# A change to a kernel

A Trainium2 kernel in raw Bass. Each change is traced through the code before it is run; then its result is given, and at the end why.

## The inputs

From the reference program:

~~~python
kernel_name = 'mk_decoder_postln_d1_seqx_r8_e1b203'
~~~

The reference program's inputs, by name, type and shape:

~~~text
x: float32 [1, 1024, 128]
ctx_1024: float32 [1, 6404, 128]
mask_SxS2_ik0: int32 [1024, 6404]
L0_attn_Wq: float32 [128, 128]
L0_attn_bq: float32 [128]
L0_attn_Wk: float32 [128, 8]
L0_attn_bk: float32 [8]
L0_attn_Wv: float32 [128, 8]
L0_attn_bv: float32 [8]
L0_attn_Wo: float32 [128, 128]
L0_attn_bo: float32 [128]
L0_xattn_Wq: float32 [128, 128]
L0_xattn_bq: float32 [128]
L0_xattn_Wk: float32 [128, 128]
L0_xattn_bk: float32 [128]
L0_xattn_Wv: float32 [128, 128]
L0_xattn_bv: float32 [128]
L0_xattn_Wo: float32 [128, 128]
L0_xattn_bo: float32 [128]
L0_ffn_router_w: float32 [8, 128]
L0_ffn_router_b: float32 [8]
L0_ffn_expert_w: float32 [8, 128, 128]
L0_ffn_expert_b: float32 [8, 128]
~~~

## The kernel

This version passes the check below. Parts that the changes do not touch are left out, as marked.

~~~python
from contextlib import ExitStack
from functools import partial
import concourse.bass as bass
from concourse import mybir
F32 = mybir.dt.float32
BF16 = mybir.dt.bfloat16
I32 = mybir.dt.int32
U8 = mybir.dt.uint8
ALU = mybir.AluOpType
ACT = mybir.ActivationFunctionType
AX = mybir.AxisListType
ds = bass.ds
P = 128
D = 128
Q = 1024
QT = Q // P
HEADS = 16
DH = D // HEADS
GH = 2
NG = HEADS // GH
KEYS = 6404
PAIR = 256
NP = -(-KEYS // PAIR)
KPAD = NP * PAIR
FRONT = KPAD - KEYS
NB = KPAD // P
SELF_PAIRS = Q // PAIR
MIN_PAIRS = 3
SPLIT = 3
SROWS = SPLIT * SPLIT * DH
PEN = SROWS
MAXROW = SROWS + 1
KR = MAXROW + SPLIT
CH = GH * PAIR // P
NBANK = GH * QT * PAIR // 512
E = 8
EPS = 1e-5
SCALE = float(DH) ** -0.5
PENALTY = -(2.0 ** 100)
VW = DH + 1
def decoder_layer(nc, t, out):
    ctx = ExitStack()
    with ctx:
        def sb(name, shape, dt=F32):
            return ctx.enter_context(nc.sbuf_tensor(name, shape, dt))
        def ps(name, shape):
            return ctx.enter_context(nc.psum_tensor(name, shape, F32))
        def sem(name):
            return ctx.enter_context(nc.semaphore(name))
        def dram(name, shape, dt):
            return nc.dram_tensor(name, shape, dt, kind="Internal").ap()
# ... lines 52 to 67 left out
        Kx = sb("Kx", [P, 3, GH, KPAD], BF16)
        prob = sb("prob", [P, CH, Q])
        Vs = sb("Vs", [P, Q // P, VW])
        Vx = sb("Vx", [P, NB, HEADS, VW])
        vst = sb("vst", [P, 2, GH, VW])
        real = sb("real", [P, NB])
        ctxs = sb("ctxs", [P, PAIR])
# ... lines 75 to 85 left out
        mxp = sb("mxp", [GH * QT, SPLIT, P], BF16)
        osb = sb("osb", [P, 512])
        rden = sb("rden", [P, 4, 2 * GH])
        attn = sb("attn", [P, QT, D])
# ... lines 90 to 105 left out
        coefT = sb("coefT", [E, P])
        qf, qr = prob[:, 0, :], prob[:, 1, :]
        qp = prob[:, 2:4, :].bitcast(BF16)[:, :, :].rearrange("p a q -> p (a q)")[:, 0:SPLIT * Q] \
            .rearrange("p (a q) -> p a q", a=SPLIT)
        aT = prob[:, 0, :]
        kp8 = [m_[0:DH, h * 4:h * 4 + 4, :].rearrange("p a b -> p (a b)") for m_, h in ((grow, 0), (grow, 1), (gcol, 0))]
        kf8 = gint[0:DH, 0:4, :].rearrange("p a b -> p (a b)").bitcast(F32)
# ... lines 113 to 123 left out
        ST = [ps(f"ST{n}", [P, Q]) for n in range(2)]
        SR = [ps(f"SR{n}", [P, 512]) for n in range(2)]
        O = ps("O", [P, 512])
        M = ps("M", [P, 512])
# ... lines 128 to 139 left out
        def S(name):
            return sems[name]
        block = ctx.enter_context(nc.Block())
        def kstack(a, g, rows, hh, start, size):
            if a == "s":
                return Kself[0:rows, ds(start, size)]
            return Kx[0:rows, g % 3, hh, ds(start, size)]
        def loop(eng, start, end):
            if isinstance(end, int):
                yield from range(start, end)
            else:
                with eng.Fori(start, end) as i:
                    yield i
        def at(eng, value):
            return value if isinstance(value, int) else eng.snap(value)
        def wait_count(eng, semaphore, value):
            eng.wait_ge(semaphore, value)
            eng.sem_inc(S("passed"), 1)
        def pe_attention(pe, a, n, n1, general):
            rows_r = SROWS if a == "s" else SROWS + 1
            def row_bank(g, U, i, j):
                pe.wait_ge(S(a + "_row_free"), U * NBANK + (j + 1))
                hh = j // (NBANK // GH)
                for r in range(2):
                    qt = 2 * (j % (NBANK // GH)) + r
                    o = SR[j % 2][:, r * PAIR:(r + 1) * PAIR]
                    mm = nc.tensor.matmul(o, Qs[0:rows_r, GH * g + hh, qt * P:(qt + 1) * P],
                                          kstack(a, g, rows_r, hh, i * PAIR, PAIR),
                                          start=True, stop=not general, skip_group_check=True)
                    if general:
                        mm = nc.tensor.matmul(o, penI[:, :], grow[:, qt, :], start=False, stop=True,
                                              skip_group_check=True)
                mm.then_inc(S(a + "_row_ready"), 1)
            def row_begin(U):
                if general:
                    pe.wait_ge(S("grow_ready"), U + 1)
            def row_end():
                if general:
                    pe.drain().then_inc(S("grow_free"), 1)
            def column(g, T, i, c):
                b, hh = c // GH, c % GH
                pe.wait_ge(S(a + "_exp"), T * CH + (c + 1))
                if general and c == 0:
                    pe.wait_ge(S("gcol_ready"), T + 1)
                for half in range(2):
                    mm = nc.tensor.matmul(ST[c % 2][:, half * 512:(half + 1) * 512],
                                          kstack(a, g, KR, hh, i * PAIR + b * P, P),
                                          Qs[0:KR, GH * g + hh, half * 512:(half + 1) * 512],
                                          start=True, stop=not general, skip_group_check=True)
                    if general:
                        for qt in range(4 * half, 4 * half + 4):
                            mm = nc.tensor.matmul(ST[c % 2][:, qt * P:(qt + 1) * P],
                                                  gcol[:, qt, b * P:(b + 1) * P], penI[:, :],
                                                  start=False, stop=(qt % 4 == 3),
                                                  skip_group_check=True)
                mm.then_inc(S(a + "_col_ready"), 1)
                if general and c == CH - 1:
                    pe.drain().then_inc(S("gcol_free"), 1)
            def values(T, i, b, back=0):
                pe.wait_ge(S(a + "_exp"), T * CH + (GH * b + GH + 2 - CH * back))
                if a == "x":
                    pe.wait_ge(S("v_staged"), T * 2 + (b + 1 - 2 * back))
                for hh in range(GH):
                    for half in range(2):
                        r = 32 * (2 * hh + half)
                        v = Vs[:, 2 * i + b, :] if a == "s" else vst[:, b, hh, :]
                        mm = nc.tensor.matmul(O[r:r + VW, :], v,
                                              prob[:, GH * b + hh, half * 512:(half + 1) * 512],
                                              start=False, stop=False, skip_group_check=True)
                mm.then_inc(S(a + "_pv"), 1)
            def clear_o(g):
                if g:
                    pe.wait_ge(S(a + "_o_copied"), g)
                nc.tensor.matmul(O[:, :], zrow[:, 0:P], zrow[:, :], start=True, stop=False,
                                 skip_group_check=True)
            def max_turn(g):
                pe.wait_ge(S(a + "_mx"), n1 * (g + 1))
                if g >= 2:
                    pe.wait_ge(S(a + "_normed"), g - 1)
                nc.tensor.transpose(M[0:GH * QT, 0:P], mx[:, g % 2, :], ident[:, :]) \
                    .then_inc(S(a + "_mx_turned"), 1)
            def o_turn(g):
                pe.wait_ge(S(a + "_o_copied"), g + 1)
                pe.wait_ge(S(a + "_mx_copied"), min(g + 2, NG))
                for t_ in range(4):
                    mm = nc.tensor.transpose(M[:, t_ * P:(t_ + 1) * P], osb[:, t_ * P:(t_ + 1) * P],
                                             ident[:, :])
                mm.then_inc(S(a + "_o_turned"), 1)
            def loaded(g):
                if a == "x":
                    pe.wait_ge(S(f"kx_in{g % 3}"), n * (4 * 16 * (g // 3 + 1)))
            loaded(0)
            row_begin(0)
            for j in range(NBANK):
                row_bank(0, 0, 0, j)
            row_end()
            for i in loop(pe, 1, n):
                row_begin(i)
                for j in range(NBANK):
                    row_bank(0, i, i, j)
                row_end()
            loaded(1)
            row_begin(n)
            for j in range(NBANK):
                row_bank(1, n, 0, j)
                if j == 1:
                    max_turn(0)
            row_end()
            for g in range(NG):
                rows = g + 1 < NG
                T0 = at(pe, n * g)
                pe.wait_ge(S(f"{a}_max_in{g % 2}"), 16 * SPLIT * (g // 2 + 1))
                U0 = at(pe, T0 + n + 1)
                if rows:
                    row_begin(U0)
                column(g, T0, 0, 0)
                if rows:
                    row_bank(g + 1, U0, 1, 0), row_bank(g + 1, U0, 1, 1)
                column(g, T0, 0, 1)
                if rows:
                    row_bank(g + 1, U0, 1, 2), row_bank(g + 1, U0, 1, 3)
                column(g, T0, 0, 2)
                clear_o(g)
                if rows:
                    row_bank(g + 1, U0, 1, 4), row_bank(g + 1, U0, 1, 5)
                if g:
                    o_turn(g - 1)
                column(g, T0, 0, 3)
                if rows:
                    row_bank(g + 1, U0, 1, 6), row_bank(g + 1, U0, 1, 7)
                    row_end()
                values(T0, 0, 0)
                for i in loop(pe, 1, n1):
                    T = at(pe, T0 + i)
                    U = at(pe, T + n + 1)
                    if rows:
                        row_begin(U)
                    column(g, T, i, 0)
                    if rows:
                        row_bank(g + 1, U, i + 1, 0), row_bank(g + 1, U, i + 1, 1)
                    column(g, T, i, 1)
                    if rows:
                        row_bank(g + 1, U, i + 1, 2), row_bank(g + 1, U, i + 1, 3)
                    values(T, i - 1 if a == "s" else None, 1, back=1)
                    column(g, T, i, 2)
                    if rows:
                        row_bank(g + 1, U, i + 1, 4), row_bank(g + 1, U, i + 1, 5)
                    column(g, T, i, 3)
                    if rows:
                        row_bank(g + 1, U, i + 1, 6), row_bank(g + 1, U, i + 1, 7)
                        row_end()
                    values(T, i, 0)
                more = g + 2 < NG
                T = at(pe, T0 + n1)
                U = at(pe, T + n + 1)
                if more:
                    loaded(g + 2)
                    row_begin(U)
                column(g, T, n1, 0)
                if more:
                    row_bank(g + 2, U, 0, 0), row_bank(g + 2, U, 0, 1)
                column(g, T, n1, 1)
                if rows:
                    max_turn(g + 1)
                values(T, n1 - 1 if a == "s" else None, 1, back=1)
                column(g, T, n1, 2)
                if more:
                    row_bank(g + 2, U, 0, 2), row_bank(g + 2, U, 0, 3)
                column(g, T, n1, 3)
                if more:
                    row_bank(g + 2, U, 0, 4), row_bank(g + 2, U, 0, 5)
                values(T, n1, 0)
                if more:
                    row_bank(g + 2, U, 0, 6), row_bank(g + 2, U, 0, 7)
                    row_end()
                values(T, n1, 1)
            o_turn(NG - 1)
        def act_attention(act, a, n):
            with act.Fori(0, n * NG) as T:
                for c in range(CH):
                    act.wait_ge(S(a + "_col_ready"), T * CH + (c + 1))
                    if c % GH == 0:
                        act.wait_ge(S(a + "_pv"), T * 2 + (c // GH + 1))
                    nc.scalar.activation(prob[:, c, :], ST[c % 2][:, :], ACT.Exp).then_inc(S(a + "_exp"), 1)
        def dve_attention(dve, a, n, n1):
            parts = [0]
            def row_max(g, U, j, first):
                dve.wait_ge(S(a + "_row_ready"), U * NBANK + (j + 1))
                o = mx[:, g % 2, 2 * j:2 * j + 2] if first else mxt[:, 2 * j:2 * j + 2]
                nc.vector.tensor_reduce(o, SR[j % 2][:, :].rearrange("p (r k) -> p r k", r=2), AX.X,
                                        ALU.max).then_inc(S(a + "_row_free"), 1)
            def row_later(g, U, updates):
                for j in range(NBANK):
                    row_max(g, U, j, False)
                dve.wait_ge(S(a + "_row_free"), U * NBANK + (NBANK + 2))
                nc.vector.tensor_tensor(mx[:, g % 2, :], mx[:, g % 2, :], mxt[:, :], ALU.max) \
                    .then_inc(S(a + "_mx"), 1)
                (dve.wait_ge if a == "s" else partial(wait_count, dve))(S(a + "_mx"), updates)
            def split_max(g):
                def chain(ins):
                    parts[0] += 1
                    ins.then_inc(S(a + "_mx_chain"), 1)
                    dve.wait_ge(S(a + "_mx_chain"), parts[0])
                dve.wait_ge(S(a + "_mx_turned"), g + 1)
                if g:
                    dve.wait_ge(S(f"{a}_max_in{(g - 1) % 2}"), 16 * SPLIT * ((g - 1) // 2 + 1))
                nc.vector.tensor_scalar(negm[:, :], M[0:GH * QT, 0:P], -1.0, None, ALU.mult) \
                    .then_inc(S(a + "_mx_copied"), 1)
                dve.wait_ge(S(a + "_mx_copied"), g + 1)
                chain(nc.vector.tensor_copy(mxp[:, 0, :], negm[:, :]))
                chain(nc.vector.tensor_tensor(negr[:, :], negm[:, :], mxp[:, 0, :], ALU.subtract))
                chain(nc.vector.tensor_copy(mxp[:, 1, :], negr[:, :]))
                chain(nc.vector.tensor_tensor(negm[:, :], negr[:, :], mxp[:, 1, :], ALU.subtract))
                nc.vector.tensor_copy(mxp[:, 2, :], negm[:, :]).then_inc(S(a + "_mx_parts"), 1)
                dve.wait_ge(S(a + "_mx_parts"), g + 1)
            def copy_o(g):
                dve.wait_ge(S(a + "_pv"), n * (2 * (g + 1)) + 2)
                nc.vector.tensor_copy(osb[:, :], O[:, :]).then_inc(S(a + "_o_copied"), 1)
            def normalise(g):
                dve.wait_ge(S(a + "_o_turned"), g + 1)
                o = M[:, :].rearrange("p (t h f r) -> p t h f r", t=4, h=GH, f=2)
                nc.vector.reciprocal(rden[:, :, :], M[:, :].rearrange("p (t s r) -> p t s r", t=4, s=4)
                                     [:, :, :, DH]).then_inc(S(a + "_rden"), 1)
                dve.wait_ge(S(a + "_rden"), g + 1)
                rd = rden[:, :, :].rearrange("p t (h f) -> p t h f", h=GH)
                for hh in range(GH):
                    for half in range(2):
                        h0 = (GH * g + hh) * DH
                        ins = nc.vector.tensor_tensor(
                            attn[:, 4 * half:4 * half + 4, h0:h0 + DH], o[:, :, hh, half, 0:DH],
                            rd[:, :, hh, half].unsqueeze(2).to_broadcast([P, 4, DH]), ALU.mult)
                ins.then_inc(S(a + "_normed"), 1)
            dve.sem_inc(S(a + "_row_free"), 2)
            for j in range(NBANK):
                row_max(0, 0, j, True)
            for i in loop(dve, 1, n):
                row_later(0, i, i)
            for j in range(NBANK):
                row_max(1, n, j, True)
                if j == 1:
                    split_max(0)
            for g in range(NG):
                T0 = at(dve, n * g)
                done = at(dve, n1 * (g + 1))
                if g:
                    copy_o(g - 1)
                if g + 1 < NG:
                    row_later(g + 1, at(dve, T0 + n + 1), done + 1)
                if g:
                    normalise(g - 1)
                if g + 1 < NG:
                    for i in loop(dve, 1, n1):
                        row_later(g + 1, at(dve, T0 + n + 1 + i), done + 1 + i)
                    U = at(dve, T0 + n + n)
                    for j in range(NBANK):
                        if g + 2 < NG:
                            row_max(g + 2, U, j, True)
                        if j == 1:
                            split_max(g + 1)
            copy_o(NG - 1)
            normalise(NG - 1)
        def sp_max_rows(sp, a, g):
            sp.wait_ge(S(a + "_mx_parts"), g + 1)
            for k in range(SPLIT):
                sp.dma_start(Qs[MAXROW + k:MAXROW + k + 1, GH * g:GH * (g + 1), :]
                             .rearrange("o h (t f) -> o (h t) f", f=P),
                             mxp[:, k, :]).then_inc(S(f"{a}_max_in{g % 2}"), 16)
        def split3(e, src, rest, parts, chain):
            chain(e.tensor_copy(parts[0], src))
            chain(e.tensor_tensor(rest, src, parts[0], ALU.subtract))
            chain(e.tensor_copy(parts[1], rest))
            chain(e.tensor_tensor(src, rest, parts[1], ALU.subtract))
            chain(e.tensor_copy(parts[2], src))
        def chainer(eng, name):
            n_ = [0]
            def chain(ins):
                n_[0] += 1
                ins.then_inc(S(name), 1)
                eng.wait_ge(S(name), n_[0])
            return chain
        @block.sync
        def _(sp):
            def load(dst, src, name):
                sp.dma_start(dst, src).then_inc(S(name), 16)
# ... lines 424 to 447 left out
            def stack_q(a):
                base = {"s": 0, "x": 1}[a]
                for k in range(SPLIT):
                    sp.wait_ge(S(a + "_q_parts"), 2 * k + 1)
                    load(qd[k], qp[:, k, :], "q_out")
                sp.wait_ge(S("q_out"), 48 * (base + 1))
                for k in range(SPLIT):
                    for b in range(SPLIT):
                        r = (k * SPLIT + b) * DH
                        load(Qs[r:r + DH, :, :], qd[k].rearrange("(h d) q -> d h q", d=DH), a + "_q_in")
# ... lines 458 to 462 left out
            for k in range(SPLIT):
                load(Kself[k * SPLIT * DH:(k + 1) * SPLIT * DH, :], ksd[:, :], "k_in")
            for g in range(NG):
                sp_max_rows(sp, "s", g)
            sp.wait_ge(S("steered"), 1)
# ... lines 468 to 470 left out
            load(tail[0, :].rearrange("(a b) -> a b", a=NB), penr[:, :], "krow")
            with sp.Fori(0, n) as i:
                p = sp.snap(nc.s_assert_within(p0 + i, 0, NP - 1))
                wait_count(sp, S("x_v_ready"), i)
# ... lines 475 to 482 left out
            def load_k(g):
                if g >= 3:
                    wait_count(sp, S("x_pv"), n * (2 * (g - 2)) + 2)
                with sp.Fori(0, n) as i:
                    p = sp.snap(nc.s_assert_within(p0 + i, 0, NP - 1))
                    for k in range(SPLIT):
# ... lines 489 to 496 left out
            for g in range(3):
                load_k(g)
            for g in range(NG):
                sp_max_rows(sp, "x", g)
                if g >= 1 and g + 2 < NG:
                    load_k(g + 2)
            sp.wait_ge(S("x_normed"), NG)
            load(bo[:, :], t["bo_x"].rearrange("(o f) -> o f", o=1).to_broadcast([P, D]), "bo2")
            load(we, t["we"].rearrange("d (e o) -> d e o", e=E), "bo2")
# ... lines 506 to 510 left out
        def _(pool):
# ... lines 512 to 527 left out
            split3(g_, kf8, kr8, [kp8[b] for b in range(SPLIT)], ch)
            half = KPAD // 4
            def load_mask(q):
                if q >= 2:
                    pool.wait_ge(S("mask_used"), 4 * (q - 1))
                pool.dma_start(maskI[q % 2], t["mask"][q * P:(q + 1) * P, :]).then_inc(S(f"mask_in{q % 2}"), 16)
            load_mask(0)
            load_mask(1)
            for q in range(QT):
                pool.wait_ge(S(f"mask_in{q % 2}"), 16 * (q // 2 + 1))
                dst = acc8 if q == 0 else dead8
                for c in range(4):
                    w = slice(c * half, (c + 1) * half)
                    g_.tensor_scalar(dst[:, w], maskI[q % 2][:, w], 0.0, None, ALU.is_equal) \
                        .then_inc(S("mask_used"), 1)
                pool.wait_ge(S("mask_used"), 4 * (q + 1))
# ... lines 544 to 559 left out
                def ch(ins):
                    k[0] += 1
                    ins.then_inc(S("x_k_parts"), 1)
                    wait_count(pool, S("x_k_parts"), c5 + k[0])
                split3(g_, kf[:, :], kr[:, :], [kp[:, b, :] for b in range(SPLIT)], ch)
            def stage_v(g, T, i, b):
                wait_count(pool, S("x_pv"), T * 2 + (b + 1))
                g_.tensor_copy(vst[:, b, :, :], Vx[:, ds(i * 2 + b, 1), GH * g:GH * (g + 1), :]
                               .rearrange("p o h d -> p (o h) d")).then_inc(S("v_staged"), 1)
            def gen_fetch(dst, view, U, i):
                wait_count(pool, S(view + "_free"), U + 1)
                pool.dma_start(gint[:, :, :], t["mask"].rearrange("(t p) k -> p t k", p=P)
                               [:, :, ds(i * PAIR, PAIR)]).then_inc(S(view + "_in"), 16)
                wait_count(pool, S(view + "_in"), U * 16 + 16)
                g_.tensor_scalar(dst[:, :, :], gint[:, :, :], 0.0, None, ALU.is_equal) \
                    .then_inc(S(view + "_ready"), 1)
                wait_count(pool, S(view + "_ready"), U + 1)
            def stream(gen):
                if gen:
# ... lines 579 to 582 left out
                    gen_fetch(grow, "grow", n, 0)
                def step(g, T, i, gr, ir):
                    if gen:
                        gen_fetch(gcol, "gcol", T, i)
                        if gr < NG:
                            gen_fetch(grow, "grow", pool.snap(T + n + 1), ir)
                    stage_v(g, T, i, 0)
                    stage_v(g, T, i, 1)
                for g in range(NG):
                    T0 = at(pool, n * g)
                    with pool.Fori(0, n1) as i:
                        step(g, pool.snap(T0 + i), i, g + 1, i + 1)
                    step(g, pool.snap(T0 + n1), n1, g + 2, 0)
            wait_count(pool, S("vx_made"), n * 4)
            with pool.If(general == 1):
                stream(True)
            with pool.Else():
                stream(False)
        def layer_norm(dve, a, chain):
            for q in range(QT):
                dve.wait_ge(S(a + "_res"), q + 1)
                chain(nc.vector.bn_stats(stat[:, q, :], x[:, q, :]))
                nc.vector.bn_aggr(mv[:, q, :], stat[:, q, :]).then_inc(S(a + "_var"), 1)
            dve.wait_ge(S(a + "_std"), 1)
            chain(nc.vector.reciprocal(rstd[:, :], rstd[:, :]))
        @block.vector
        def _(dve):
            v = nc.vector
            ch = chainer(dve, "dve_chain")
            v.memset(Kself[64:96, :], 1.0).then_inc(S("cst"), 1)
            v.memset(Qs[64:96, :, :], 1.0).then_inc(S("cst"), 1)
            v.memset(Vs[:, :, :], 1.0).then_inc(S("vs_ones"), 1)
            def scaled_q(a, bq):
                dve.wait_ge(S(a + "_q_ready"), 1)
                dve.wait_ge(S("in_x" if a == "s" else "in_w"), 16 * (7 if a == "s" else 14))
                ch(v.tensor_scalar(qf, ST[0][:, :], bq[:, 0:1], SCALE, ALU.add, ALU.mult))
                n_ = [0]
                def c2(ins):
                    n_[0] += 1
                    ins.then_inc(S(a + "_q_parts"), 1)
                    dve.wait_ge(S(a + "_q_parts"), n_[0])
                split3(v, qf, qr, [qp[:, b, :] for b in range(SPLIT)], c2)
            dve.wait_ge(S("s_k_ready"), 1)
            v.tensor_scalar(kf8, ST[1][0:DH, :], bk_s[:, 0:1], None, ALU.add).then_inc(S("s_k_ev"), 1)
            scaled_q("s", bq_s)
            dve.wait_ge(S("s_v_ready"), 1)
            dve.wait_ge(S("vs_ones"), 1)
            v.tensor_tensor(Vs[:, :, 0:DH], M[:, 0:QT * DH].rearrange("p (b d) -> p b d", d=DH),
                            bv_s[:, :].unsqueeze(1).to_broadcast([P, QT, DH]), ALU.add) \
                .then_inc(S("vs_made"), 1)
# ... lines 633 to 650 left out
            ch(v.tensor_copy(cnt[:, :], M[:, 0:NB]))
            ch(v.tensor_scalar(lp[:, 0:NB], cnt[:, :], float(Q), None, ALU.is_lt))
            v.scalar_tensor_tensor(out=lp[:, NB:2 * NB], in0=cnt[:, :], scalar=0.0, in1=lp[:, 0:NB],
                                   op0=ALU.is_gt, op1=ALU.mult).then_inc(S("flags"), 1)
            dve.wait_ge(S("flag_sums"), 1)
            ch(v.tensor_reduce(sm[:, 0, :], M[:, 64:64 + NB].rearrange("p (k b) -> p k b", b=2), AX.X, ALU.max))
            ch(v.tensor_reduce(sc1[:, 1:2], M[:, 64 + NB:64 + 2 * NB], AX.X, ALU.max))
            ch(v.tensor_scalar(sm[:, 0, :], sm[:, 0, :], 0.0, None, ALU.is_gt))
            dve.wait_ge(S("in_w"), 16 * 14)
            ch(v.tensor_tensor(sm[:, 1, :], sm[:, 0, :], down[:, :], ALU.mult))
            ch(v.tensor_reduce(sc1[:, 2:3], sm[:, 1, :], AX.X, ALU.max))
            ch(v.tensor_scalar(sc1[:, 3:4], sc1[:, 2:3], 0.0, None, ALU.is_equal))
            ch(v.tensor_scalar(sc1[:, 4:5], sc1[:, 1:2], 0.0, None, ALU.is_gt))
            ch(v.tensor_tensor(sc1[:, 5:6], sc1[:, 3:4], sc1[:, 4:5], ALU.max))
            ch(v.tensor_scalar(sc1[:, 6:7], sc1[:, 5:6], float(NP), None, ALU.mult))
            ch(v.tensor_tensor(sc1[:, 6:7], sc1[:, 6:7], sc1[:, 2:3], ALU.max))
            ch(v.tensor_scalar(sc1[:, 6:7], sc1[:, 6:7], float(MIN_PAIRS), None, ALU.max))
            ch(v.tensor_scalar(sc1[:, 7:8], sc1[:, 6:7], -1.0, float(NP), ALU.mult, ALU.add))
            ch(v.tensor_copy(steer[0:1, 0:1], sc1[0:1, 7:8]))
            ch(v.tensor_copy(steer[0:1, 1:2], sc1[0:1, 6:7]))
            ch(v.tensor_scalar(steer[0:1, 3:4], sc1[0:1, 6:7], -1.0, None, ALU.add))
            v.tensor_copy(steer[0:1, 2:3], sc1[0:1, 5:6]).then_inc(S("steered"), 1)
            ch(v.tensor_scalar(sc1[:, 0:1], sc1[:, 5:6], -PENALTY, PENALTY, ALU.mult, ALU.add))
# ... lines 674 to 676 left out
            n = dve.snap(dve.value_load(steer[0:1, 1:2], min_val=MIN_PAIRS, max_val=NP))
            n1 = dve.snap(dve.value_load(steer[0:1, 3:4], min_val=MIN_PAIRS - 1, max_val=NP - 1))
            p0 = dve.snap(dve.value_load(steer[0:1, 0:1], min_val=0, max_val=NP - MIN_PAIRS))
            with dve.Fori(0, n) as i:
                dve.wait_ge(S("x_k_ready"), i + 1)
                dve.wait_ge(S("x_k_parts"), i * 5)
                v.tensor_scalar(kf[:, :], ST[0][:, 0:PAIR], bk_x[:, 0:1], None, ALU.add).then_inc(S("x_k_ev"), 1)
                dve.wait_ge(S("x_v_ready"), i + 1)
                for b in range(2):
# ... lines 686 to 690 left out
                    v.tensor_scalar(dst[:, :, 0:DH], vf[:, b, :].rearrange("p (h d) -> p h d", d=DH),
                                    real[:, ds(blk, 1)], None, ALU.mult).then_inc(S("vx_made"), 1)
                    v.tensor_copy(dst[:, :, DH:DH + 1], real[:, ds(blk, 1)].unsqueeze(1)
                                  .to_broadcast([P, HEADS, 1])).then_inc(S("vx_made"), 1)
                dve.wait_ge(S("vx_made"), i * 4 + 4)
            project_out("s")
            scaled_q("x", bq_x)
            dve_attention(dve, "x", n, n1)
            project_out("x")
            dve.wait_ge(S("logits"), 1)
            L = M[:, 0:QT * E].rearrange("p (t e) -> p t e", e=E)
            def bc(a):
                return a.unsqueeze(2).to_broadcast([P, QT, E])
# ... lines 704 to 718 left out
                v.tensor_copy(coefT[:, :], M[0:E, 128:128 + P]).then_inc(S("coefT_copied"), 1)
                dve.wait_ge(S("y_all"), q + 1)
                dve.wait_ge(S("y_bias"), q + 1)
                ch(v.tensor_tensor(x[:, q, :], x[:, q, :], M[:, 256:256 + D], ALU.add))
                for e in range(E):
                    ins = v.scalar_tensor_tensor(out=x[:, q, :], in0=ST[q % 2][:, e * D:(e + 1) * D],
                                                 scalar=lg[:, 5, q, e:e + 1], in1=x[:, q, :],
                                                 op0=ALU.mult, op1=ALU.add)
                    if e + 1 < E:
                        ch(ins)
                ins.then_inc(S("f_res"), 1)
            layer_norm(dve, "f", ch)
            for q in range(QT):
                v.tensor_scalar(attn[:, q, :], x[:, q, :], mv[:, q, 0:1], rstd[:, q:q + 1],
                                ALU.subtract, ALU.mult).then_inc(S("out_done"), 1)
        @block.scalar
        def _(act):
            def std(a):
                act.wait_ge(S(a + "_var"), QT)
                act.wait_ge(S("cst"), 8)
                nc.scalar.activation(rstd[:, :], mv[:, :, 1], ACT.Sqrt, bias=eps[:, 0:1]).then_inc(S(a + "_std"), 1)
            act.sem_inc(S("s_exp"), 2)
            act_attention(act, "s", SELF_PAIRS)
            std("s")
            act.wait_ge(S("steered"), 1)
            n = act.snap(act.value_load(steer[0:1, 1:2], min_val=MIN_PAIRS, max_val=NP))
            act.sem_inc(S("x_exp"), 2)
            act_attention(act, "x", n)
            std("x")
            act.wait_ge(S("shifted"), 1)
            nc.scalar.activation(lg[:, 2], lg[:, 1], ACT.Exp).then_inc(S("router_exp"), 1)
            std("f")
        @block.tensor
        def _(pe):
            mmul = nc.tensor.matmul
            pe.wait_ge(S("in_x"), 16 * 7)
            for h in range(2):
                mm = mmul(ST[1][0:DH, h * 512:(h + 1) * 512], wk_s[:, :], xT[:, h * 512:(h + 1) * 512],
                          start=True, stop=True)
            mm.then_inc(S("s_k_ready"), 1)
            def project_q(a, w):
                for h in range(2):
                    mm = mmul(ST[0][:, h * 512:(h + 1) * 512], w[:, :], xT[:, h * 512:(h + 1) * 512],
                              start=True, stop=True)
                mm.then_inc(S(a + "_q_ready"), 1)
            project_q("s", wq_s)
            for b in range(Q // P):
                mm = mmul(M[:, b * DH:(b + 1) * DH], xT[:, b * P:(b + 1) * P], wv_s[:, :], start=True, stop=True)
            mm.then_inc(S("s_v_ready"), 1)
            pe.wait_ge(S("cst"), 8)
            pe.wait_ge(S("in_w"), 16 * 14)
# ... lines 770 to 775 left out
            pe.sem_inc(S("s_pv"), 2)
            pe_attention(pe, "s", SELF_PAIRS, SELF_PAIRS - 1, False)
            pe.wait_ge(S("s_normed"), NG)
            pe.wait_ge(S("mask_counts"), 1)
            for j in range(NB):
                mm = mmul(M[:, j:j + 1], acc[:, j * P:(j + 1) * P], ones[:, 0:1], start=True, stop=True)
            mm.then_inc(S("counted"), 1)
            pe.wait_ge(S("flags"), 1)
            mmul(M[:, 64:64 + 2 * NB], ones[:, :], lp[:, :], start=True, stop=True)
            nc.tensor.transpose(M[0:NB, 192:192 + P], cnt[:, :], ident[:, :]).then_inc(S("flag_sums"), 1)
            pe.wait_ge(S("steered"), 1)
            n = pe.snap(pe.value_load(steer[0:1, 1:2], min_val=MIN_PAIRS, max_val=NP))
            n1 = pe.snap(pe.value_load(steer[0:1, 3:4], min_val=MIN_PAIRS - 1, max_val=NP - 1))
            general = pe.snap(pe.value_load(steer[0:1, 2:3], min_val=0, max_val=1))
            with pe.Fori(0, n) as i:
                pe.wait_ge(S("ctx_in"), i * 16 + 16)
                pe.wait_ge(S("vx_made"), i * 4)
                mmul(ST[0][:, 0:PAIR], wk_x[:, :], ctxs[:, :], start=True, stop=True).then_inc(S("x_k_ready"), 1)
                for b in range(2):
                    mm = mmul(ST[1][:, b * D:(b + 1) * D], ctxs[:, b * P:(b + 1) * P], wv_x[:, :],
                              start=True, stop=True)
                mm.then_inc(S("x_v_ready"), 1)
            def project_out(a, w):
                pe.wait_ge(S(a + "_normed"), NG)
                if a == "s":
                    pe.wait_ge(S("vx_made"), n * 4)
                for q in range(QT):
                    mm = nc.tensor.transpose(ST[0][:, q * P:(q + 1) * P], attn[:, q, :], ident[:, :])
                mm.then_inc(S(a + "_aT"), 1)
                pe.wait_ge(S(a + "_aT_copied"), 1)
                for q in range(QT):
                    mm = mmul(ST[1][:, q * D:(q + 1) * D], aT[:, q * P:(q + 1) * P], w[:, :], start=True, stop=True)
                    if q % 4 == 3:
                        mm.then_inc(S(a + "_y"), 1)
                pe.wait_ge(S(a + "_x"), QT)
                for q in range(QT):
                    mm = nc.tensor.transpose(ST[0][:, q * P:(q + 1) * P], x[:, q, :], ident[:, :])
                mm.then_inc(S(a + "_xT"), 1)
                pe.wait_ge(S(a + "_xT_copied"), 1)
            project_out("s", wo_s)
# ... lines 816 to 818 left out
            pe.sem_inc(S("x_pv"), 2)
            with pe.If(general == 1):
                pe_attention(pe, "x", n, n1, True)
            with pe.Else():
                pe_attention(pe, "x", n, n1, False)
            project_out("x", wo_x)
            for q in range(QT):
                mm = mmul(M[:, q * E:(q + 1) * E], xT[:, q * P:(q + 1) * P], wr[:, :], start=True, stop=True)
            mm.then_inc(S("logits"), 1)
            pe.wait_ge(S("bo2"), 32)
            for q in range(QT):
                if q >= 2:
                    pe.wait_ge(S("f_res"), q - 1)
                for h in range(2):
                    mm = mmul(ST[q % 2][:, h * 512:(h + 1) * 512], xT[:, q * P:(q + 1) * P],
                              we[:, 4 * h:4 * h + 4, :].rearrange("p e o -> p (e o)"), start=True, stop=True)
                mm.then_inc(S("y_all"), 1)
                pe.wait_ge(S("coef"), 1)
                if q:
                    pe.wait_ge(S("f_res"), q)
                nc.tensor.transpose(M[0:E, 128:128 + P], lg[:, 5, q, :], ident[:, :]).then_inc(S("coefT"), 1)
                pe.wait_ge(S("coefT_copied"), q + 1)
                mmul(M[:, 256:256 + D], coefT[:, :], be[:, :], start=True, stop=True).then_inc(S("y_bias"), 1)
def kernel(**inputs):
    import numpy as np
    import concourse.bacc as bacc
    from concourse.bass_utils import run_bass_kernel_spmd
    a = {k: np.asarray(v) for k, v in inputs.items()}
# ... lines 847 to 858 left out
    }
    nc = bacc.Bacc("TRN2", target_bir_lowering=False, num_devices=1)
    arrays, t = {}, {}
    for name, v in laid.items():
        v = np.ascontiguousarray(v)
        arrays["in_" + name] = v
        t[name] = nc.dram_tensor("in_" + name, v.shape, mybir.dt.from_np(v.dtype), kind="ExternalInput").ap()
    out = nc.dram_tensor("out_0", (Q, D), F32, kind="ExternalOutput").ap()
# ... lines 867 to 870 left out
~~~

## The check

Each version is built for the chip and then run in the instruction-level simulator with its race detector on. The run must end, and the outputs must be finite and agree with the reference within bounds. A version can fail by a data race, a semaphore race, a deadlock, NaN or inf, wrong values, a read of memory that it has not written, or a refusal by the build. The simulator fills memory that was never written with NaN and refuses most reads of bytes that still belong to an earlier tile.

## Change 1, to the kernel above

~~~diff
--- before.py
+++ after.py
@@ -195,18 +195,18 @@
                 mm.then_inc(S(a + "_col_ready"), 1)
                 if general and c == CH - 1:
                     pe.drain().then_inc(S("gcol_free"), 1)
-            def values(T, i, b, back=0):
-                pe.wait_ge(S(a + "_exp"), T * CH + (GH * b + GH + 2 - CH * back))
-                if a == "x":
+            def values(T, i, b, hh, back=0):
+                pe.wait_ge(S(a + "_exp"), T * CH + (GH * b + hh + 3 - CH * back))
+                if a == "x" and hh == 0:
                     pe.wait_ge(S("v_staged"), T * 2 + (b + 1 - 2 * back))
-                for hh in range(GH):
-                    for half in range(2):
-                        r = 32 * (2 * hh + half)
-                        v = Vs[:, 2 * i + b, :] if a == "s" else vst[:, b, hh, :]
-                        mm = nc.tensor.matmul(O[r:r + VW, :], v,
-                                              prob[:, GH * b + hh, half * 512:(half + 1) * 512],
-                                              start=False, stop=False, skip_group_check=True)
-                mm.then_inc(S(a + "_pv"), 1)
+                for half in range(2):
+                    r = 32 * (2 * hh + half)
+                    v = Vs[:, 2 * i + b, :] if a == "s" else vst[:, b, hh, :]
+                    mm = nc.tensor.matmul(O[r:r + VW, :], v,
+                                          prob[:, GH * b + hh, half * 512:(half + 1) * 512],
+                                          start=False, stop=False, skip_group_check=True)
+                if hh == GH - 1:
+                    mm.then_inc(S(a + "_pv"), 1)
             def clear_o(g):
                 if g:
                     pe.wait_ge(S(a + "_o_copied"), g)
@@ -245,82 +245,67 @@
                 if j == 1:
                     max_turn(0)
             row_end()
+            def step(g, T, i, rg, ri, first=False, last=False):
+                U = at(pe, T + n + 1) if rg < NG else None
+                def rows(j):
+                    if rg < NG:
+                        row_bank(rg, U, ri, j)
+                def before(hh):
+                    if not (first and g == 0):
+                        values(T, (i - 1) % n if a == "s" else None, 1, hh, back=1)
+                if rg < NG:
+                    row_begin(U)
+                rows(0)
+                if first:
+                    before(0), rows(1), before(1), rows(2)
+                    pe.wait_ge(S(f"{a}_max_in{g % 2}"), 16 * SPLIT * (g // 2 + 1))
+                    column(g, T, i, 0), rows(3), column(g, T, i, 1)
+                else:
+                    column(g, T, i, 0), rows(1), before(0), rows(2)
+                    if last and g + 1 < NG:
+                        max_turn(g + 1)
+                    column(g, T, i, 1), rows(3), before(1)
+                rows(4), column(g, T, i, 2)
+                if first:
+                    clear_o(g)
+                rows(5), values(T, i, 0, 0), rows(6)
+                if first and g:
+                    o_turn(g - 1)
+                column(g, T, i, 3), rows(7)
+                if rg < NG:
+                    row_end()
+                values(T, i, 0, 1)
             for g in range(NG):
-                rows = g + 1 < NG
                 T0 = at(pe, n * g)
-                pe.wait_ge(S(f"{a}_max_in{g % 2}"), 16 * SPLIT * (g // 2 + 1))
-                U0 = at(pe, T0 + n + 1)
-                if rows:
-                    row_begin(U0)
-                column(g, T0, 0, 0)
-                if rows:
-                    row_bank(g + 1, U0, 1, 0), row_bank(g + 1, U0, 1, 1)
-                column(g, T0, 0, 1)
-                if rows:
-                    row_bank(g + 1, U0, 1, 2), row_bank(g + 1, U0, 1, 3)
-                column(g, T0, 0, 2)
-                clear_o(g)
-                if rows:
-                    row_bank(g + 1, U0, 1, 4), row_bank(g + 1, U0, 1, 5)
-                if g:
-                    o_turn(g - 1)
-                column(g, T0, 0, 3)
-                if rows:
-                    row_bank(g + 1, U0, 1, 6), row_bank(g + 1, U0, 1, 7)
-                    row_end()
-                values(T0, 0, 0)
+                step(g, T0, 0, g + 1, 1, first=True)
                 for i in loop(pe, 1, n1):
-                    T = at(pe, T0 + i)
-                    U = at(pe, T + n + 1)
-                    if rows:
-                        row_begin(U)
-                    column(g, T, i, 0)
-                    if rows:
-                        row_bank(g + 1, U, i + 1, 0), row_bank(g + 1, U, i + 1, 1)
-                    column(g, T, i, 1)
-                    if rows:
-                        row_bank(g + 1, U, i + 1, 2), row_bank(g + 1, U, i + 1, 3)
-                    values(T, i - 1 if a == "s" else None, 1, back=1)
-                    column(g, T, i, 2)
-                    if rows:
-                        row_bank(g + 1, U, i + 1, 4), row_bank(g + 1, U, i + 1, 5)
-                    column(g, T, i, 3)
-                    if rows:
-                        row_bank(g + 1, U, i + 1, 6), row_bank(g + 1, U, i + 1, 7)
-                        row_end()
-                    values(T, i, 0)
-                more = g + 2 < NG
-                T = at(pe, T0 + n1)
-                U = at(pe, T + n + 1)
-                if more:
+                    step(g, at(pe, T0 + i), i, g + 1, i + 1)
+                if g + 2 < NG:
                     loaded(g + 2)
-                    row_begin(U)
-                column(g, T, n1, 0)
-                if more:
-                    row_bank(g + 2, U, 0, 0), row_bank(g + 2, U, 0, 1)
-                column(g, T, n1, 1)
-                if rows:
-                    max_turn(g + 1)
-                values(T, n1 - 1 if a == "s" else None, 1, back=1)
-                column(g, T, n1, 2)
-                if more:
-                    row_bank(g + 2, U, 0, 2), row_bank(g + 2, U, 0, 3)
-                column(g, T, n1, 3)
-                if more:
-                    row_bank(g + 2, U, 0, 4), row_bank(g + 2, U, 0, 5)
-                values(T, n1, 0)
-                if more:
-                    row_bank(g + 2, U, 0, 6), row_bank(g + 2, U, 0, 7)
-                    row_end()
-                values(T, n1, 1)
+                step(g, at(pe, T0 + n1), n1, g + 2, 0, last=True)
+            for hh in range(GH):
+                values(at(pe, n * NG), n1 if a == "s" else None, 1, hh, back=1)
             o_turn(NG - 1)
         def act_attention(act, a, n):
-            with act.Fori(0, n * NG) as T:
+            def step(T):
                 for c in range(CH):
                     act.wait_ge(S(a + "_col_ready"), T * CH + (c + 1))
                     if c % GH == 0:
                         act.wait_ge(S(a + "_pv"), T * 2 + (c // GH + 1))
                     nc.scalar.activation(prob[:, c, :], ST[c % 2][:, :], ACT.Exp).then_inc(S(a + "_exp"), 1)
+            def copy_o(g):
+                act.wait_ge(S(a + "_pv"), n * (2 * (g + 1)) + 2)
+                if g:
+                    act.wait_ge(S(a + "_o_turned"), g)
+                nc.scalar.copy(osb[:, :], O[:, :]).then_inc(S(a + "_o_copied"), 1)
+            for g in range(NG):
+                T0 = at(act, n * g)
+                if g:
+                    copy_o(g - 1)
+                step(T0)
+                with act.Fori(1, n) as i:
+                    step(at(act, T0 + i))
+            copy_o(NG - 1)
         def dve_attention(dve, a, n, n1):
             parts = [0]
             def row_max(g, U, j, first):
@@ -352,9 +337,6 @@
                 chain(nc.vector.tensor_tensor(negm[:, :], negr[:, :], mxp[:, 1, :], ALU.subtract))
                 nc.vector.tensor_copy(mxp[:, 2, :], negm[:, :]).then_inc(S(a + "_mx_parts"), 1)
                 dve.wait_ge(S(a + "_mx_parts"), g + 1)
-            def copy_o(g):
-                dve.wait_ge(S(a + "_pv"), n * (2 * (g + 1)) + 2)
-                nc.vector.tensor_copy(osb[:, :], O[:, :]).then_inc(S(a + "_o_copied"), 1)
             def normalise(g):
                 dve.wait_ge(S(a + "_o_turned"), g + 1)
                 o = M[:, :].rearrange("p (t h f r) -> p t h f r", t=4, h=GH, f=2)
@@ -381,8 +363,6 @@
             for g in range(NG):
                 T0 = at(dve, n * g)
                 done = at(dve, n1 * (g + 1))
-                if g:
-                    copy_o(g - 1)
                 if g + 1 < NG:
                     row_later(g + 1, at(dve, T0 + n + 1), done + 1)
                 if g:
@@ -394,9 +374,8 @@
                     for j in range(NBANK):
                         if g + 2 < NG:
                             row_max(g + 2, U, j, True)
-                        if j == 1:
+                        if j == 2:
                             split_max(g + 1)
-            copy_o(NG - 1)
             normalise(NG - 1)
         def sp_max_rows(sp, a, g):
             sp.wait_ge(S(a + "_mx_parts"), g + 1)
@@ -737,11 +716,13 @@
                 act.wait_ge(S(a + "_var"), QT)
                 act.wait_ge(S("cst"), 8)
                 nc.scalar.activation(rstd[:, :], mv[:, :, 1], ACT.Sqrt, bias=eps[:, 0:1]).then_inc(S(a + "_std"), 1)
+            act.preload_act_table(ACT.Exp)
             act.sem_inc(S("s_exp"), 2)
             act_attention(act, "s", SELF_PAIRS)
             std("s")
             act.wait_ge(S("steered"), 1)
             n = act.snap(act.value_load(steer[0:1, 1:2], min_val=MIN_PAIRS, max_val=NP))
+            act.preload_act_table(ACT.Exp)
             act.sem_inc(S("x_exp"), 2)
             act_attention(act, "x", n)
             std("x")
~~~

### Trace

1. The hunks in diff order:
   - `values` takes one `hh` per call: `O`, `prob[:, GH*b+hh]`, `Vs`/`vst`, waits on `_exp` and `v_staged`, one `_pv` at `hh == GH-1`.
   - The PE group loop becomes `step(...)`. The second value half of T-1 always moves into step T, `clear_o`, `o_turn` and `max_turn` change place, and two values close the last group. Touches `ST`, `SR`, `O`, `M`.
   - `act_attention` is split per group and now owns `copy_o`, which reads `O`, writes `osb`, waits `_pv` and `_o_turned`, and increments `_o_copied`.
   - The DVE loses `copy_o`, and `split_max(g+1)` moves from `j == 1` to `j == 2`.
   - Two `act.preload_act_table(ACT.Exp)` calls are added.

2. The exponent counts in `values`. ACT pre-adds 2 to `_exp`, so chunk c of T is done at 2+4T+c+1 = 4T+c+3. The new wait is `T * CH + (GH * b + hh + 3 - CH * back)` with c = 2b+hh, the same number. With T=5, b=1, hh=1, back=1 it is 20+6-4 = 22, and chunk 3 of T=4 ends at 16+6 = 22. Exact.

3. Does skipping the `v_staged` wait at `hh == 1` expose `vst[:, b, 1, :]`? `stage_v` copies both heads in one instruction, and `hh == 0` waits for it earlier in the same PE stream. For back=1, b=1 the wait is 2T; `stage_v(T-1, 1)` is increment 2(T-1)+2 = 2T. Closed.

4. The `_pv` counts. PE pre-adds 2. Increments still alternate b=0, b=1: step T emits values(T-1,1) and then values(T,0), and the two calls after the loop supply the last. ACT at c=0 waits 2T+1, which is values(T-1,0); at c=2 it waits 2T+2, which is values(T-1,1). Each increment sits on the last matmul of `hh=1`, and the Trainium skill (TensorE page) states that matmuls complete in program order, so the `hh=0` reads are covered too.

5. Can a middle step jam? PE order in step T: column 0 (exp ≥ 4T+1), before(0) (4T+1), column 1 (4T+2), before(1) (4T+2), column 2 (4T+3), values(T,0,0) (4T+3), column 3 (4T+4), values(T,0,1) (4T+4). ACT's c=0 and c=1 of T need `_pv` 2T+1, given at the end of step T-1. Chunk 2 needs 2T+2, given by before(1), and nothing before that waits for chunk 2 of T. No cycle.

6. The first step of a group, g=1, self attention, n=4, T=4: rows 0, before(0) (exp ≥ 17), rows 1, before(1) (exp ≥ 18), which makes `_pv` 2+8 = 10. ACT's `copy_o(0)` waits `n*(2*1)+2` = 10. Then come columns 0 and 1. Column 2 waits exp ≥ 19, chunk 0 of T=4, which ACT issues after `copy_o(0)`. `clear_o(1)` waits `_o_copied` ≥ 1, then the new values begin. No value of the old group follows the clear, and none of the new precedes it. At g=0 `before` is skipped and `clear_o(0)` precedes values(0,0,0). The index `(i - 1) % n` at i=0 is 3, so `Vs[:, 7, :]`, the old group's last block, is right.

7. Is `osb` overwritten while transposed? `copy_o(g)` waits `_o_turned` ≥ g, the finish of `o_turn(g-1)`, which lies in the first step of g, long before `copy_o(g)`'s `_pv`. For cross attention's `copy_o(0)`, PE issued the self transposes earlier in its in-order stream, before any matmul that raises `x_pv`. `_o_copied` now has ACT as its only incrementer. ScalarE may read PSUM and write SBUF; the operands are fp32.

8. Bank `M`. `max_turn(g+1)` waits `_normed` ≥ g for g ≥ 1, so normalise(g-1) has finished with `M`. `o_turn(g-1)` waits `_mx_copied` ≥ g+1, so split_max(g) has read the maxima. At g=0, max_turn(1) follows the `max_in0` wait, which sits behind split_max(0). Between groups, bank `O` is read by ACT only between before(1) and `clear_o`. No collision.

9. Does `split_max` at `j == 2` match PE? In the last step PE issues rows 0, column 0, rows 1, before(0), rows 2, then `max_turn(g+1)`. Rows 2 waits `_row_free` ≥ 8U+3, which is row_max j=0. The DVE does j=0,1,2 and then waits `_mx_turned` ≥ g+2. All three banks precede the turn on PE, so neither side waits ahead. Had the split stayed at 1, rows 2 would still go. At g=6 there are no rows, `max_turn(7)` still runs because `g + 1 < NG`, and j=2 still reaches split_max(7). row_max(g+2) writes `mx[:, g%2]`, while the turn reads the other slot.

10. DVE against the first step: row_later(g+1, T0+n+1) consumes all eight banks before normalise(g-1), and PE's rows 0 to 7 of that U need none later. `o_turn(g-1)` waits for ACT and for an earlier split, not for normalise. U runs 0..n-1, n, then T+n+1; for n=4, T=3 it is 8, group 2 block 0. Every U is used once.

11. SP and Pool. `load_k(3)` waits `x_pv` ≥ 2n+2, now reached in the first step of group 1, ahead of the `max_in` wait. `sp_max_rows(1)` is issued before it, and `loaded(3)` comes only in group 1's last step, so no loop forms. `Kx` slot reads by group 0 precede that `_pv` on PE. In general mode, Pool fetches gcol(T), then grow(T+n+1), on frees from step T-1, then stages values; `stage_v(T,1)` waits before(1) of step T, which needs only the previous stage. The left-out part of `load_k` and `stream` is unchanged.

12. End: values at `n*NG` wait exp 32n+1 and 32n+2, and `_pv` reaches 16n+2, exactly `copy_o(7)`. Then `o_turn(7)` waits `_o_copied` ≥ 8 and `_mx_copied` ≥ 8. ACT runs T0 plus `Fori(1, n)`, n steps per group, 8n in total, matching PE.

13. `preload_act_table` is a builder call that neither the code nor the Trainium skill describes. Its sites are on ACT, before loops of Exp; Copy sits in every table set by the skill's ScalarE page, so `copy_o` leaves the Exp set active. A Sqrt in `std` lies between the two preloads, and the second restores Exp.

14. No race, lost increment or cycle appeared. The riskiest new access is ACT's read of `O` between groups, closed by `act.wait_ge(S(a + "_pv"), n * (2 * (g + 1)) + 2)` on one side and `pe.wait_ge(S(a + "_o_copied"), g)` on the other. What remains is the unseen builder call. The forecast is a pass.

Verdict before the run: it passes the check (chance of passing: 85 in 100).

### Result

The version failed with a data race.

~~~text
PsumBankConflict: PSUM bank conflict (core 0): PE WRITE(M) and the earlier DVE READ(M) both use PSUM bank 7, partitions 0-31, and nothing orders them: the earlier instruction is DVE instruction #374 and engine PE is only synchronized with DVE instructions through #369.
Prior Instruction I-3295 : DVE TensorTensor out=[dt.float32@attn_set+616:[[1024, 128], [128, 4], [1, 8]]] in=[dt.float32@M_set+96:[[512, 128], [128, 4], [1, 8]], dt.float32@rden_set+3:[[16, 128], [4, 4], [0, 8]]] op=AluOpType.mult  update:S[s_normed]++1
Current Instruction I-7617 :  PE Matmult wait:S[s_mx_copied]>=8 out=[dt.float32@M_set:[[512, 128], [1, 128]]] in=[dt.float32@ident_set:[[128, 128], [1, 128]], dt.float32@osb_set:[[512, 128], [1, 128]]] start_tensor_calc=True stop_tensor_calc=True is_transpose=True tile_size=(128, 128) tile_position=(0, 0) 
~~~

## Trying a fix

PE instruction I-7617 writes `M` from `osb` after `s_mx_copied>=8`; the earlier DVE I-3295 (#374) is the last multiply of a `normalise`, carrying `s_normed`. PE knows DVE only through #369. Counting back, #371 to #374 are four multiplies, #370 the reciprocal, and #369 the last copy of `split_max(7)`, so the reader is `normalise(6)` and the writer `o_turn(7)`. Formerly `copy_o(7)` followed `normalise(6)` on the DVE, so `_o_copied` >= 8 covered it. The change moved `copy_o` to ACT. For g from 1 to 6, `max_turn(g + 1)` still waits `_normed` >= g before `o_turn(g)`; no `max_turn(8)` exists. The repair can supply `_normed` >= 7. A wait inside `o_turn` states it for every group and for both attentions, without returning the copy to the DVE.

~~~diff
--- before.py
+++ after.py
@@ -222,4 +222,6 @@
                 pe.wait_ge(S(a + "_o_copied"), g + 1)
                 pe.wait_ge(S(a + "_mx_copied"), min(g + 2, NG))
+                if g:
+                    pe.wait_ge(S(a + "_normed"), g)
                 for t_ in range(4):
                     mm = nc.tensor.transpose(M[:, t_ * P:(t_ + 1) * P], osb[:, t_ * P:(t_ + 1) * P],
~~~

`o_turn(7)` now waits for seven `_normed` increments, the last of which sits on I-3295's multiply. `normalise(6)` needs only `_o_turned` >= 7, given in group 7's first step, so the wait cannot close a cycle. For g from 1 to 6 the count was already required by `max_turn(g + 1)`. The change adds no increment and no space. What remains is a fault in the cross attention, which the stopped run may not have reached. Chance of passing: 88 in 100.

The patched version passed the check.

The run confirms that `_normed` >= 7 before `o_turn(7)` clears the message and that no later fault shows in the check; the patched version was not run on a chip. The patch cures the fault. Only the wait at g = 7 adds order: for g from 1 to 6 `max_turn(g + 1)` already asks for the same count. It keeps `copy_o` on ACT and gives up only the missing order's unsafe overlap.

## Why change 1 failed

A wait orders an engine only behind the work that precedes the counted increments, and `_o_copied` now counts ACT's copies, none of which waits for the reads of `M` in normalise(6).

The other wait, `pe.wait_ge(S(a + "_mx_copied"), min(g + 2, NG))`, covers normalise(g-1) through split_max(g+1) for g from 1 to 6. At g=7 the clamp leaves the count where g=6 had it, and DVE issues split_max(7) before normalise(6).

The Trainium skill's PSUM page says such an overlap raises a collision error. Most of group 7 separates the accesses, so whether a chip would overlap them is unclear (not run).

The trace in hindsight. Step 8 fell short. It closed bank `M` with "`o_turn(g-1)` waits `_mx_copied` ≥ g+1, so split_max(g) has read the maxima". That covers split_max's read; normalise, the other DVE reader of `M`, was checked only against `max_turn`, so its "No collision" was false.

Step 7 saw that "`_o_copied` now has ACT as its only incrementer" but did not ask which DVE work the old increment vouched for. Step 10 stated that `o_turn(g-1)` does not wait for normalise, and used it only to rule out a deadlock. Step 12 listed both waits of `o_turn(7)` and checked only that their counts are reached.

Putting g=7 into `min(g + 2, NG)`, and setting split_max(7) against normalise(6) in the DVE's order, would have shown the gap. Step 14's "No race" was false too. The `preload_act_table` calls, named as the remaining doubt, stand unchanged in the patched version, which passed.

To carry over. When an increment moves to another engine, list every earlier access of the old engine that waiters relied on through its program order, and recheck each on every trip, the last included, where a clamp such as `min(g + 2, NG)` stops advancing.
